# A change to a kernel

A Trainium2 kernel in Tile for eight cores. Each change is traced through the code before it is run; then its result is given, and at the end why.

## The inputs

From the reference program:

~~~python
kernel_name = 'mk_macaron_d1_jaxref_r4_05bff1'
~~~

The reference program's inputs, by name, type and shape, before any split over the cores:

~~~text
L0_attn_x: bfloat16 [2, 2048, 256]
L0_attn_Wp: bfloat16 [256, 40]
L0_attn_bp: bfloat16 [40]
L0_attn_Wv: bfloat16 [256, 256]
L0_attn_Wo: bfloat16 [256, 256]
L0_ffn_attn_nw: bfloat16 [256]
L0_ffn_attn_nb: bfloat16 [256]
L0_ffn_wg: bfloat16 [256, 8]
L0_ffn_inter_w: bfloat16 [8, 256, 1024]
L0_ffn_inter_b: bfloat16 [8, 1024]
L0_ffn_output_w: bfloat16 [8, 1024, 256]
L0_ffn_output_b: bfloat16 [8, 256]
L0_ffn_res_inter_w: bfloat16 [256, 1024]
L0_ffn_res_inter_b: bfloat16 [1024]
L0_ffn_res_output_w: bfloat16 [1024, 256]
L0_ffn_res_output_b: bfloat16 [256]
L0_ffn_res_coef: bfloat16 [256, 2]
~~~

## The kernel

This version passes the check below. Parts that the changes do not touch are left out, as marked.

~~~python
import concourse.bass as bass
import concourse.tile as tile
from concourse import mybir
F32 = mybir.dt.float32
F16 = mybir.dt.float16
BF16 = mybir.dt.bfloat16
I32 = mybir.dt.int32
U32 = mybir.dt.uint32
ALU = mybir.AluOpType
ACT = mybir.ActivationFunctionType
AX = mybir.AxisListType
GROUPS = [list(range(8))]
# ... lines 13 to 21 left out
class Kernel:
    def __init__(self, tc, ins, outs):
        self.tc, self.nc, self.ins, self.out = tc, tc.nc, ins, outs[0]
    def constants(self, cp):
        nc, ins = self.nc, self.ins
# ... lines 27 to 29 left out
        self.wgc = cp.tile([128, 2, 10], BF16, name="wgc_bf")
        self.colb = cp.tile([128, 20], BF16, name="colb")
        def column(lo, n, name, eng):
            src = ins[name][:] if len(ins[name].shape) == 1 else ins[name][0, :]
# ... lines 34 to 41 left out
        def load(name, shape, src, late=False):
            t = cp.tile(shape, BF16, name=name)
            if late:
                late_loads.append((t, src))
            else:
                nc.sync.dma_start(out=t[:], in_=src)
            return t
        def load_late():
            for t, src in late_loads:
                first = t[0:1, 0:1] if len(t.shape) == 2 else t[0:1, 0, 0:1]
                nc.gpsimd.memset(first, 0.0)
                nc.sync.dma_start(out=t[:], in_=src)
        self.load_late = load_late
# ... lines 55 to 61 stand in the diff
        self.rb2 = load("rb2", [1, 256], ins["L0_ffn_res_output_b"].rearrange("(o n) -> o n", o=1), late=True)
        self.wv = load("wv", [128, 2, 256], ins["L0_attn_Wv"].rearrange("(k p) n -> p k n", p=128), late=True)
        self.wp = load("wp", [128, 2, 40], ins["L0_attn_Wp"].rearrange("(k p) n -> p k n", p=128), late=True)
        self.bp = load("bp", [128, 40], ins["L0_attn_bp"][:].partition_broadcast(128), late=True)
        self.wo = load("wo", [128, 2, 256], ins["L0_attn_Wo"].rearrange("(k p) n -> p k n", p=128), late=True)
        ones = cp.tile([128, 128], F32, name="ones")
        nc.gpsimd.memset(ones[:], 1.0)
        def tile(name, shape, dt=F32, fill=None):
            t = cp.tile(shape, dt, name=name)
            if fill is not None:
                nc.gpsimd.memset(t[:], fill)
            return t
        def select(name, dt, op):
            t = tile(name, [128, 128], dt)
            nc.gpsimd.affine_select(out=t[:], in_=ones[:], compare_op=op, fill=0.0, base=0, pattern=[[1, 128]], channel_multiplier=-1)
# ... lines 77 to 82 stand in the diff
        nc.gpsimd.memset(self.epsr[:, 1:2], 1e-17)
        self.onesb = tile("onesb", [1, 128], BF16, fill=1.0)
        ones256 = tile("ones256", [128, 128], fill=1.0 / 256.0)
        self.rev8 = tile("rev8", [128, 8])
        ramp(self.rev8[:], -1, 8, base=8)
        self.id16 = select("id16", F16, ALU.is_equal)
        self.id32 = select("id32", F32, ALU.is_equal)
        self.zero = tile("zero", [32, 128], fill=0.0)
# ... lines 91 to 96 left out
        self.cols = tile("cols", [128, 20])
        self.myrev = tile("myrev", [128, 1])
        self.bw = tile("bw", [128, 10])
        self.gh = tile("gh", [128, 2, 10], F16)
        self.gl = tile("gl", [128, 2, 10], F16)
        gw = tile("gw", [128, 2, 10])
        w32 = tile("w32", [128, 2, 10])
        bcol = tile("bcol", [128, 2, 128])
        self.mpre = tile("mpre", [32, 4, 128], F16)
        self.wcol = tile("wcol", [128, 1])
        io32 = tile("io32", [32, 32])
# ... lines 108 to 128 stand in the diff
            self.upperi = select("upperi", F32, ALU.is_ge)
            nc.gpsimd.memset(self.row[32:33, :], 0.0)
            nc.gpsimd.memset(self.row[32:33, 128:129], 1.0)
            ramp(self.row[0:32, 129:130], 0, 1, mult=128)
            ramp(self.nrow[:, 129:130], 0, 1, mult=-128)
            ramp(self.g1[32:33, :], 1, 512)
            ramp(io32[:], 1, 32)
            ramp(jcol[:], 0, 1, mult=1)
            self.ones16 = tile("ones16", [128, 1], F16, fill=1.0)
            self.upper16 = select("upper16", F16, ALU.is_gt)
        self.constants_late = constants_late
        def constants_attention():
            self.causal = select("causal", F16, ALU.is_ge)
            for d in range(5):
                nc.gpsimd.memset(wf[:, :, (1 << d):(2 << d)], sum(2.0 ** -k for k in range(d + 1, 6)) / 5.0)
# ... lines 144 to 149 stand in the diff
            nc.vector.tensor_copy(self.myrev[:], self.rev8[:, bass.ds(pid, 1)])
        self.setup_routing = setup_routing
        def setup_blocks():
            mp4 = tile("mp4", [32, 4])
            nc.vector.tensor_scalar(out=mp4[:], in0=io32[:, bass.ds(pid * 4, 4)], scalar1=jcol[:], scalar2=None, op0=ALU.is_gt)
            nc.vector.tensor_copy(self.mpre[:], mp4[:].unsqueeze(2).to_broadcast([32, 4, 128]))
        self.setup_blocks = setup_blocks
        def setup_wcol(ps):
            pw = ps.tile([128, 128], F16, name="pw", tag="sm")
            nc.tensor.transpose(pw[:], wf[:].rearrange("p a f -> p (a f)"), self.id16[:])
            nc.vector.tensor_copy(self.wcol[:], pw[:, 0:1])
        self.setup_wcol = setup_wcol
    def stat_tiles(self, sp):
        self.st = sp.tile([128, 4, 6], F32, name="st")
        self.mv = sp.tile([128, 4, 2], F32, name="mv")
        self.sq = sp.tile([128, 2, 4], F32, name="sq")
# ... lines 166 to 182 stand in the diff
        self.nc.scalar.activation(out=z16[:, i, :], in_=xt[:, i, :], func=ACT.Identity, scale=self.rs[:, e, i:i + 1], bias=self.nms[:, i:i + 1])
    def send_z(self, cc, n, z16, i):
        zv = self.zall[n][:, :].rearrange("(r i p) c -> i p r c", i=4, p=128)
        return cc.remote_dma_broadcast_einops(zv[i], z16[:, i, :], remote_sem=self.sems[3 * n], repeat="R p c -> S p R c", exact_deps=True)
    def front(self, sp, pp, cc, xt):
        nc = self.nc
        z16 = sp.tile([128, 4, 256], F16, name="z16")
        xp = pp.tile([128, 2, 512], BF16, name="xp", tag="tr", bufs=2)
# ... lines 191 to 209 stand in the diff
                for k in range(2):
                    nc.tensor.matmul(lg[:, i, :], lhsT=xs[:, k, i * 128:(i + 1) * 128], rhs=g[:, k, :], start=t == 0 and k == 0, stop=t == 1 and k == 1)
        return z16, lg
    def ffn(self, sp, pp, cc, n, xt, z16, lg, emit):
# ... lines 214 to 216 left out
        mv, rs, nms, cols = self.mv, self.rs, self.nms, self.cols
# ... lines 218 to 221 left out
        else:
            nc.vector.tensor_tensor(out=lgs[:], in0=lg[:], in1=self.lx[:], op=ALU.add)
            nc.vector.tensor_tensor(out=lgs[:], in0=lgs[:], in1=rs_all, op=ALU.mult)
        nc.vector.tensor_tensor(out=lgs[:], in0=lgs[:], in1=self.bw[:].unsqueeze(1).to_broadcast([128, 4, 10]), op=ALU.add)
# ... lines 226 to 228 left out
        rev = self.rev8[:].unsqueeze(1).to_broadcast([128, 4, 8])
        mx8 = mx[:, :, 0:1].to_broadcast([128, 4, 8])
        nc.vector.tensor_tensor(out=oh[:], in0=lgs[:, :, 0:8], in1=mx8, op=ALU.is_equal)
        nc.vector.tensor_tensor(out=oh[:], in0=oh[:], in1=rev, op=ALU.mult)
# ... lines 233 to 244 stand in the diff
            for k in range(2):
                nc.tensor.transpose(zt[:, k, i * 128:(i + 1) * 128], z16[:, i, k * 128:(k + 1) * 128], self.id16[:])
        at16 = sp.tile([128, 2, 512], F16, name="at16")
        def affine(dst, src, k, eng):
            if eng is nc.scalar:
# ... lines 250 to 265 stand in the diff
        nc.tensor.transpose(vt[:], vflat, self.id32[:])
        mt = sp.tile([32, 128], F32, name="mt")
        nc.vector.tensor_scalar(out=mt[:], in0=vt[:], scalar1=self.myrev[0:32, :], scalar2=None, op0=ALU.is_equal)
        cum = sp.tile([32, 128], F32, name="cum")
        nc.vector.tensor_tensor_scan(out=cum[:], data0=mt[:], data1=self.zero[:], initial=0.0, op0=ALU.add, op1=ALU.add)
        res1(1)
# ... lines 272 to 277 stand in the diff
        nc.vector.tensor_scalar(out=g1[0:32, :], in0=self.io16[:], scalar1=pb[:, 0:1], scalar2=None, op0=ALU.is_ge)
        nc.vector.tensor_scalar(out=row[0:32, 128:129], in0=pb[:, 0:1], scalar1=-1.0, scalar2=None, op0=ALU.mult)
# ... lines 280 to 282 left out
        tok = sp.tile([128, 4], U32, name="tok")
        junk = sp.tile([128, 128], F16, name="junk")
# ... lines 285 to 291 stand in the diff
                nc.tensor.matmul(sel[:, u, 0:130], lhsT=g1[0:33, c * 128:(c + 1) * 128], rhs=row[0:33, :], start=True, stop=False)
                nc.tensor.matmul(sel[:, u, 0:130], lhsT=g3[:, c * 128:(c + 1) * 128], rhs=nrow[:], start=False, stop=True)
        for h, sel in enumerate(sels):
            for u in range(2):
                c = 2 * h + u
                nc.vector.tensor_scalar(out=junk[:], in0=sel[:, u, 0:128], scalar1=sel[:, u, 128:129], scalar2=None,
                                        op0=ALU.is_le, op1=ALU.add, accum_out=ct[:, c:c + 1])
                nc.vector.tensor_tensor(out=tok[:, c:c + 1], in0=sel[:, u, 129:130], in1=ct[:, c:c + 1], op=ALU.add)
        cc.wait_inc(s_z, self.inc_z, acquire=[zall[:, :]])
# ... lines 301 to 310 stand in the diff
        oho = sp.tile([128, 4, 8], F16, name="oho")
# ... lines 312 to 317 stand in the diff
        def load_half(h):
            xt_ = pp.tile([128, 2, 256], F16, name="xet", tag="tr", bufs=2)
            for u in range(2):
                for k in range(2):
                    nc.tensor.transpose(xt_[:, k, u * 128:(u + 1) * 128], xe[:, 2 * h + u, k * 128:(k + 1) * 128], self.id16[:])
# ... lines 323 to 335 stand in the diff
            nc.tensor.matmul(po[:, c % 2, :], lhsT=he[:, k, c * 128:(c + 1) * 128], rhs=self.ew2[:, k, :], start=k == 0, stop=k == 7)
        def send_y(po, c):
# ... lines 338 to 357 stand in the diff
        nc.vector.tensor_reduce(out=loc[:], in_=lsel[:], axis=AX.X, op=ALU.add)
        sl = sp.tile([128, 4], F32, name="sl")
        nc.vector.tensor_scalar(out=sl[:], in0=vme[:], scalar1=-512.0, scalar2=4096.0, op0=ALU.mult, op1=ALU.add)
        slot = sp.tile([128, 4], U32, name="slot")
        nc.vector.scalar_tensor_tensor(out=slot[:], in0=loc[:], scalar=511.0, in1=sl[:], op0=ALU.min, op1=ALU.add)
        nc.vector.tensor_reduce(out=mx[:, :, 1], in_=lgs[:, :, 8:10], axis=AX.X, op=ALU.max)
        es = sp.tile([128, 4, 10], F32, name="es")
        nc.vector.tensor_tensor(out=es[:, :, 0:8], in0=lgs[:, :, 0:8], in1=mx8, op=ALU.subtract)
        nc.vector.tensor_tensor(out=es[:, :, 8:10], in0=lgs[:, :, 8:10], in1=mx[:, :, 1:2].to_broadcast([128, 4, 2]), op=ALU.subtract)
        po = pp.tile([128, 2, 256], F32, name="po", bufs=2)
        for m in range(8):
            first(1, m)
            if m > 1:
                for t in range(2):
                    step = 2 * (m - 2) + t
# ... lines 373 to 378 left out
        po = pp.tile([128, 2, 256], F32, name="po", bufs=2)
# ... lines 380 to 383 left out
        cc.wait_inc(s_y, inc_y, acquire=[yall[:, :]])
# ... lines 385 to 388 left out
        sm = sp.tile([128, 4, 2], F32, name="sms")
# ... lines 390 to 392 left out
        hc0 = sp.tile([128, 4], F32, name="hc0")
        wm = sp.tile([128, 4], F32, name="wm")
        nc.vector.scalar_tensor_tensor(out=hc0[:], in0=es[:, :, 8], scalar=0.5, in1=sm[:, :, 1], op0=ALU.mult, op1=ALU.mult)
        nc.vector.scalar_tensor_tensor(out=wm[:], in0=es[:, :, 9], scalar=0.5, in1=sm[:, :, 1], op0=ALU.mult, op1=ALU.mult)
        nc.vector.tensor_tensor(out=wm[:], in0=wm[:], in1=sm[:, :, 0], op=ALU.mult)
        nc.vector.scalar_tensor_tensor(out=wm[:], in0=loc[:], scalar=512.0, in1=wm[:], op0=ALU.is_lt, op1=ALU.mult)
        bsc = sp.tile([128, 4, 2], F32, name="bsc")
        nc.vector.tensor_scalar(out=bsc[:, :, 0], in0=rs[:, 0, :], scalar1=0.5, scalar2=1.0, op0=ALU.mult, op1=ALU.add)
        nc.vector.scalar_tensor_tensor(out=bsc[:, :, 1], in0=mv[:, :, 0], scalar=-0.5, in1=rs[:, 0, :], op0=ALU.mult, op1=ALU.mult)
# ... lines 402 to 418 stand in the diff
        nc, snd = self.nc, self.snd
        self.normed(self.h16, xt, i, 0)
        ht = pp.tile([128, 2, 128], F16, name="ht", tag="tr", bufs=2)
        for k in range(2):
# ... lines 423 to 429 stand in the diff
            nc.tensor.matmul(pv[:, 0:256], lhsT=hts[:, k, :], rhs=self.wv[:, k, :], start=k == 0, stop=k == 1)
        return pv
    def lead_end(self, sp, pv, i):
        nc, snd = self.nc, self.snd
        lin = sp.tile([128, 40], F32, name="lin", bufs=2)
        nc.vector.tensor_tensor(out=lin[:], in0=pv[:, 256:296], in1=self.bp[:], op=ALU.add)
        src = pv[:, 0:256].rearrange("p (h d) -> p h d", h=8)
        if i % 2 == 0:
            nc.scalar.activation(out=snd[:, :, i, 0:32], in_=src, func=ACT.Copy)
        else:
            nc.vector.tensor_copy(snd[:, :, i, 0:32], src)
        nc.scalar.activation(out=snd[:, :, i, 33:38], in_=lin[:].rearrange("p (h d) -> p h d", h=8), func=ACT.Tanh, scale=0.5)
    def exchange_heads(self, cc):
        snd = self.snd
        s = self.sems[6]
        inc = cc.remote_dma_broadcast_einops(self.rcv[:].rearrange("p (r i) f -> p r (i f)", r=8), snd[:].rearrange("p s i f -> p s (i f)"),
                                             remote_sem=s, rearrange="R P S F -> S P R F")
        cc.wait_inc(s, inc, acquire=[self.rcv[:]])
# ... lines 448 to 472 stand in the diff
        state, psum = {}, {}
        avs = pp.tile([128, 2, 4, 64], F32, name="av")
        def score(n):
            nb, c = chunks[n]
            b, Q = self.order[nb]
# ... lines 478 to 486 stand in the diff
                mm(s[:, 1, 0:384], q0 + 1, 128)
                mm(s[:, 1, 384:512], q0 + 3, 384)
            elif c == "b":
# ... lines 490 to 508 left out
        def values(n):
# ... lines 510 to 523 left out
            for x, (i, lhs, jj) in enumerate(todo):
                nc.tensor.matmul(av[:, i, 0:33], lhsT=lhs, rhs=rcv[:, 16 * b + jj, 0:33], start=first and x == 0,
                                 stop=final and x == len(todo) - 1, skip_group_check=True)
            if final:
                q0 = 16 * b + 4 * Q
                rc = ppool.tile([128, 4, 1], F32, name="rc")
# ... lines 530 to 544 stand in the diff
                    for m, (x, g) in enumerate(terms):
                        for k in range(2):
# ... lines 547 to 553 stand in the diff
                        nc.tensor.transpose(t[:, k, j * 128:(j + 1) * 128], self.wo[:, j, k * 128:(k + 1) * 128], self.idb[:])
                self.wot = sp.tile([128, 2, 256], BF16, name="wot")
                nc.vector.tensor_copy(self.wot[:], t[:])
            else:
                t = pp.tile([128, 2, 10], F32, name="tp")
                for j in range(2):
                    for m, g in enumerate((self.gh, self.gl)):
                        for k in range(2):
                            nc.tensor.matmul(t[:, j, :], lhsT=self.wot[:, k, j * 128:(j + 1) * 128], rhs=g[:, k, :],
# ... lines 563 to 598 stand in the diff
        s = self.sems[7]
        inc = cc.remote_dma_broadcast_einops(self.cr[:].rearrange("p r i d -> p r (i d)"), self.cs[:].rearrange("p (s i) d -> p s (i d)", s=8),
                                             remote_sem=s, rearrange="R P S F -> S P R F")
# ... lines 602 to 634 stand in the diff
        eng = mybir.EngineType
        order = dict(engines={eng.PE, eng.Activation, eng.DVE, eng.Pool})
        self.order = [(0, 3), (0, 0), (0, 2), (0, 1), (1, 0), (1, 3), (1, 1), (1, 2)]
        with tc.sbuf_pool(name="cp", bufs=1) as cp, tc.sbuf_pool(name="sp", bufs=1) as sp:
            self.zall = [nc.dram_tensor("zall%d" % n, [4096, 256], F16) for n in range(2)]
            self.yall = [nc.dram_tensor("yall%d" % n, [4096, 256], F16) for n in range(2)]
            self.vall = [cp.tile([128, 8, 4], F32, name="vall%d" % n) for n in range(2)]
            self.snd = cp.tile([128, 8, 4, 38], F16, name="snd")
            self.rcv = cp.tile([128, 32, 38], F16, name="rcv")
# ... lines 644 to 651 stand in the diff
            self.xs2 = {}
            every = cp.tile([128, 8, 4, 256], BF16, name="every")
            x1 = cp.tile([128, 4, 256], F32, name="x1")
            x2 = cp.tile([128, 4, 256], F32, name="x2")
            self.h16 = cp.tile([128, 4, 256], F16, name="h16")
            self.l16 = cp.tile([128, 4, 256], F16, name="l16")
            fin = cp.tile([128, 4, 256], BF16, name="fin")
            shared = [a[:, :] for a in self.zall + self.yall] + [v[:] for v in self.vall]
            shared += [self.rcv[:], self.cr[:], every[:]]
            with tc.collective(replica_groups=GROUPS, shared_outs=shared, sems=12) as cc:
# ... lines 662 to 667 stand in the diff
                    z16, lg = self.front(sp, pp, cc, self.xbf)
                    pvs = {}
# ... lines 670 to 695 stand in the diff
                        nc.vector.scalar_tensor_tensor(out=fin[:, i, :], in0=me[:, i, :], scalar=wm[:, i:i + 1], in1=base[:, i, :],
                                                       op0=ALU.mult, op1=ALU.add)
                        s = self.sems[8 + i]
                        inc = cc.remote_dma_broadcast_einops(every[:, :, i, :], fin[:, i, :], remote_sem=s, repeat="R p c -> S p R c")
                        cc.wait_inc(s, inc, acquire=[every[:, :, i, :]])
                        (nc.sync if i % 2 == 0 else nc.scalar).dma_start(out=o[:, i, :, :], in_=every[:, :, i, :])
                    self.ffn(sp, pp, cc, 1, x2, z16, lg, emit1)
def kernel(tc, ins, outs):
    Kernel(tc, ins, outs).run()
~~~

## The check

Each version is built for the chip and then run in the instruction-level simulator with its race detector on. The run must end, and the outputs must be finite and agree with the reference within bounds. A version can fail by a data race, a semaphore race, a deadlock, NaN or inf, wrong values, a read of memory that it has not written, or a refusal by the build. The simulator fills memory that was never written with NaN and refuses most reads of bytes that still belong to an earlier tile. Tile gives a tile its slot at its first write; tiles of one tag take their slots in the order in which the code first writes them, while other ready work may be reordered; a deadlock over slots is found when the kernel is built.

## Change 1, to the kernel above

~~~diff
--- before.py
+++ after.py
@@ -55,7 +55,7 @@
         column(12, 8, "L0_ffn_res_inter_b", nc.sync)
         self.rw1 = load("rw1", [128, 2, 1024], ins["L0_ffn_res_inter_w"].rearrange("(k p) n -> p k n", p=128))
         column(4, 8, "L0_ffn_inter_b", nc.sync)
-        self.ew1 = load("ew1", [128, 2, 1024], ins["L0_ffn_inter_w"].rearrange("o (k p) n -> p (o k) n", p=128))
+        self.ew1 = load("ew1", [128, 2, 1024], ins["L0_ffn_inter_w"].rearrange("o (k p) n -> p (o k) n", p=128), late=True)
         self.ew2 = load("ew2", [128, 8, 256], ins["L0_ffn_output_w"].rearrange("o (k p) n -> p (o k) n", p=128), late=True)
         self.eb2 = load("eb2", [128, 256], ins["L0_ffn_output_b"][0, :].partition_broadcast(128), late=True)
         self.rw2 = load("rw2", [128, 8, 256], ins["L0_ffn_res_output_w"].rearrange("(k p) n -> p k n", p=128), late=True)
@@ -77,6 +77,8 @@
             return t
         def ramp(ap, step, n, base=0, mult=0):
             nc.gpsimd.iota(ap, pattern=[[step, n]], base=base, channel_multiplier=mult, allow_small_or_imprecise_dtypes=True)
+        self.fill = cp.tile([128, 512], BF16, name="fill")
+        nc.vector.memset(self.fill[:], 0.5)
         self.idb = select("idb", BF16, ALU.is_equal)
         self.half = tile("half", [128, 4], fill=-0.5)
         self.epsr = tile("epsr", [128, 2], fill=1e-5)
@@ -108,21 +110,33 @@
         jcol = tile("jcol", [32, 1])
         wf = tile("wf", [128, 4, 32], F16)
         def setup_gate(ps):
-            nc.vector.tensor_copy(self.cols[:, 0:4], self.colb[:, 0:4])
-            nc.vector.tensor_copy(w32[:], self.wgc[:])
-            for k in range(2):
+            def scaled(k):
                 nc.vector.tensor_scalar(out=gw[:, k, :], in0=w32[:, k, :], scalar1=self.cols[:, k:k + 1], scalar2=None, op0=ALU.mult)
+            def shifts(k):
                 nc.vector.tensor_copy(bcol[:, k, :], self.cols[:, 2 + k:3 + k].to_broadcast([128, 128]))
-            pm = ps.tile([128, 10], F32, name="pm", tag="sm")
-            for k in range(2):
-                nc.tensor.matmul(pm[:], lhsT=ones256[:], rhs=gw[:, k, :], start=k == 0, stop=k == 1)
-            pmb = ps.tile([128, 10], F32, name="pmb", tag="po", bufs=2)
-            for k in range(2):
-                nc.tensor.matmul(pmb[:], lhsT=bcol[:, k, :], rhs=w32[:, k, :], start=k == 0, stop=k == 1)
-            nc.vector.tensor_tensor(out=gw[:], in0=gw[:], in1=pm[:].unsqueeze(1).to_broadcast([128, 2, 10]), op=ALU.subtract)
-            nc.vector.tensor_copy(self.gh[:], gw[:])
-            nc.vector.tensor_tensor(out=self.gl[:], in0=gw[:], in1=self.gh[:], op=ALU.subtract)
-            nc.vector.tensor_copy(self.bw[:], pmb[:])
+            def step0():
+                nc.vector.tensor_copy(self.cols[:, 0:4], self.colb[:, 0:4])
+                nc.vector.tensor_copy(w32[:], self.wgc[:])
+            def step1():
+                scaled(0)
+                scaled(1)
+                self.pm = ps.tile([128, 10], F32, name="pm", tag="sm")
+                for k in range(2):
+                    nc.tensor.matmul(self.pm[:], lhsT=ones256[:], rhs=gw[:, k, :], start=k == 0, stop=k == 1)
+            def step2():
+                shifts(0)
+                shifts(1)
+                self.pmb = ps.tile([128, 10], F32, name="pmb", tag="po", bufs=2)
+                for k in range(2):
+                    nc.tensor.matmul(self.pmb[:], lhsT=bcol[:, k, :], rhs=w32[:, k, :], start=k == 0, stop=k == 1)
+                self.spin(2)
+            def step3():
+                nc.vector.tensor_tensor(out=gw[:], in0=gw[:], in1=self.pm[:].unsqueeze(1).to_broadcast([128, 2, 10]), op=ALU.subtract)
+                nc.vector.tensor_copy(self.gh[:], gw[:])
+                nc.vector.tensor_tensor(out=self.gl[:], in0=gw[:], in1=self.gh[:], op=ALU.subtract)
+            def step4():
+                nc.vector.tensor_copy(self.bw[:], self.pmb[:])
+            return step0, step1, step2, step3, step4
         self.setup_gate = setup_gate
         def constants_late():
             self.upper = select("upper", F32, ALU.is_gt)
@@ -144,6 +158,8 @@
             nc.gpsimd.memset(wf[:, :, 0:1], 0.0)
             nc.gpsimd.memset(self.snd[:, :, :, 32:33], 1.0)
             nc.gpsimd.memset(self.kf[:, :, 0:1], 1.0)
+            nc.gpsimd.memset(self.kt[:], 0.0)
+            nc.gpsimd.memset(self.qt[:], 0.0)
         self.constants_attention = constants_attention
         def setup_routing():
             nc.vector.tensor_copy(self.cols[:, 4:20], self.colb[:, 4:20])
@@ -166,17 +182,21 @@
         self.rs = sp.tile([128, 2, 4], F32, name="rs")
         self.nms = sp.tile([128, 4], F32, name="nms")
         self.dum = sp.tile([128, 2], F32, name="dum")
-    def stat(self, xt, i):
-        nc = self.nc
-        nc.vector.bn_stats(out=self.st[:, i, :], in_=xt[:, i, :])
-        nc.vector.bn_aggr(out=self.mv[:, i, :], in_=self.st[:, i, :])
-    def rstd(self, lo, hi, e):
+    def bn(self, xt, i):
+        self.nc.vector.bn_stats(out=self.st[:, i, :], in_=xt[:, i, :])
+    def ag(self, i):
+        self.nc.vector.bn_aggr(out=self.mv[:, i, :], in_=self.st[:, i, :])
+    def eps(self, lo, hi, e):
         nc = self.nc
         nc.vector.tensor_scalar(out=self.sq[:, e, lo:hi], in0=self.mv[:, lo:hi, 1], scalar1=self.epsr[:, e:e + 1], scalar2=None, op0=ALU.add)
-        nc.gpsimd.tensor_tensor(out=self.rs[:, e, lo:hi], in0=self.sq[:, e, lo:hi], in1=self.half[:, lo:hi], op=ALU.pow)
+    def pow(self, lo, hi, e):
+        self.nc.gpsimd.tensor_tensor(out=self.rs[:, e, lo:hi], in0=self.sq[:, e, lo:hi], in1=self.half[:, lo:hi], op=ALU.pow)
     def neg_mean(self, lo, hi, e):
         self.nc.vector.scalar_tensor_tensor(out=self.nms[:, lo:hi], in0=self.mv[:, lo:hi, 0], scalar=-1.0, in1=self.rs[:, e, lo:hi],
                                             op0=ALU.mult, op1=ALU.mult)
+    def spin(self, n, cols=512):
+        for _ in range(n):
+            self.nc.tensor.matmul(self.spun[:, 0:cols], lhsT=self.fill[:, 0:128], rhs=self.fill[:, 0:cols], start=True, stop=True)
     def load_table(self, func):
         self.nc.scalar.activation(out=self.dum[:, 1:2], in_=self.dum[:, 0:1], func=func)
     def normed(self, z16, xt, i, e):
@@ -191,19 +211,44 @@
         for i in range(4):
             for k in range(2):
                 nc.tensor.transpose(xp[:, k, i * 128:(i + 1) * 128], xt[:, i, k * 128:(k + 1) * 128], self.idb[:])
+        self.spin(7)
         xs = sp.tile([128, 2, 512], BF16, name="xs")
-        for i in range(4):
-            self.stat(xt, i)
-            self.rstd(i, i + 1, 1)
-            if i > 0:
-                self.neg_mean(i - 1, i, 1)
-        self.neg_mean(3, 4, 1)
-        for i in range(4):
-            self.normed(z16, xt, i, 1)
-            if i == 1:
-                nc.scalar.activation(out=xs[:], in_=xp[:], func=ACT.Copy)
-        self.inc_z = sum(self.send_z(cc, 0, z16, i) for i in range(3))
-        self.setup_gate(pp)
+        gate = self.setup_gate(pp)
+        bn, ag, eps, nm = self.bn, self.ag, lambda i: self.eps(i, i + 1, 1), lambda i: self.neg_mean(i, i + 1, 1)
+        pw = lambda i: self.pow(i, i + 1, 1)
+        bn(xt, 0)
+        ag(0)
+        bn(xt, 1)
+        eps(0)
+        pw(0)
+        ag(1)
+        bn(xt, 2)
+        eps(1)
+        pw(1)
+        gate[0]()
+        ag(2)
+        gate[1]()
+        eps(2)
+        pw(2)
+        nm(0)
+        self.normed(z16, xt, 0, 1)
+        self.inc_z = self.send_z(cc, 0, z16, 0)
+        bn(xt, 3)
+        gate[2]()
+        ag(3)
+        nm(1)
+        self.normed(z16, xt, 1, 1)
+        nc.scalar.activation(out=xs[:], in_=xp[:], func=ACT.Copy)
+        eps(3)
+        pw(3)
+        self.inc_z += self.send_z(cc, 0, z16, 1)
+        nm(2)
+        self.normed(z16, xt, 2, 1)
+        gate[3]()
+        nm(3)
+        self.normed(z16, xt, 3, 1)
+        gate[4]()
+        self.constants_late()
         lg = pp.tile([128, 4, 10], F32, name="lg", tag="sm")
         for i in range(4):
             for t, g in enumerate((self.gh, self.gl)):
@@ -233,12 +278,10 @@
         vme = sp.tile([128, 4], F32, name="vme")
         nc.vector.tensor_reduce(out=vme[:], in_=oh[:], axis=AX.X, op=ALU.max)
         inc_v = cc.remote_dma_broadcast_einops(vall[:], vme[:], remote_sem=s_v, repeat="R p f -> S p R f")
-        for i in range(3, 4):
+        for i in (2, 3):
             self.inc_z += self.send_z(cc, n, z16, i)
-        self.rstd(0, 4, 0)
         if n == 0:
             self.load_late()
-            self.constants_late()
         cc.wait_inc(s_v, inc_v, acquire=[vall[:]])
         zt = pp.tile([128, 2, 512], F16, name="zt", tag="tr", bufs=2)
         for i in range(4):
@@ -250,16 +293,24 @@
                 nc.scalar.activation(out=dst, in_=src, func=ACT.Identity, scale=cols[:, k:k + 1], bias=cols[:, 2 + k:3 + k])
             else:
                 nc.vector.tensor_scalar(out=dst, in0=src, scalar1=cols[:, k:k + 1], scalar2=cols[:, 2 + k:3 + k], op0=ALU.mult, op1=ALU.add)
+        self.spin(2)
         affine(at16[:, 0, :], zt[:, 0, :], 0, nc.scalar)
         affine(at16[:, 1, :], zt[:, 1, :], 1, nc.vector)
         if n == 0:
             self.setup_routing()
         hr = sp.tile([128, 8, 512], F16, name="hid")
         def res1(m):
-            ph = pp.tile([128, 512], F32, name="ph", bufs=3)
+            ph = pp.tile([128, 512], F32, name="ph", bufs=2)
             for k in range(2):
                 nc.tensor.matmul(ph[:], lhsT=self.rw1[:, k, m * 128:(m + 1) * 128], rhs=at16[:, k, :], start=k == 0, stop=k == 1)
             nc.scalar.activation(out=hr[:, m, :], in_=ph[:], func=ACT.Gelu_apprx_tanh, bias=cols[:, 12 + m:13 + m])
+        pos = [pp.tile([128, 2, 256], F32, name="po", bufs=2) for _ in range(2)]
+        def res2(k):
+            for i in range(4):
+                o = pos[i // 2][:, i % 2, :]
+                if k == 0:
+                    nc.tensor.matmul(o, lhsT=self.onesb[:], rhs=self.rb2[:], start=i % 2 == 0, stop=False, skip_group_check=True)
+                nc.tensor.matmul(o, lhsT=hr[:, k, i * 128:(i + 1) * 128], rhs=self.rw2[:, k, :], start=False, stop=k == 7, skip_group_check=True)
         res1(0)
         vflat = vall[:].rearrange("p r i -> p (r i)")
         vt = pp.tile([32, 128], F32, name="vt", tag="sm")
@@ -272,6 +323,7 @@
         pb = pp.tile([32, 2], F32, name="pb", tag="sm")
         nc.tensor.matmul(pb[:, 0:1], lhsT=self.upper[0:32, 0:32], rhs=cum[:, 127:128], start=True, stop=True)
         nc.tensor.matmul(pb[:, 1:2], lhsT=self.upperi[0:32, 0:32], rhs=cum[:, 127:128], start=True, stop=True)
+        res1(2)
         row, nrow, g1, g3 = self.row, self.nrow, self.g1, self.g3
         nc.gpsimd.tensor_scalar(out=nrow[:, 0:128], in0=cum[:], scalar1=-1.0, scalar2=0.0, op0=ALU.mult, op1=ALU.add)
         nc.vector.tensor_copy(row[0:32, 0:128], cum[:])
@@ -285,7 +337,7 @@
         xe = sp.tile([128, 4, 256], F16, name="xe")
         sels = []
         for h in range(2):
-            sel = pp.tile([128, 2, 256], F32, name="sel", tag="po", bufs=2)
+            sel = pp.tile([128, 2, 256], F32, name="sel", tag="tr", bufs=2)
             sels.append(sel)
             for u in range(2):
                 c = 2 * h + u
@@ -301,10 +353,6 @@
         for c in range(4):
             nc.gpsimd.indirect_dma_start(out=xe[:, c, :], out_offset=None, in_=zall[:, :],
                                          in_offset=bass.IndirectOffsetOnAxis(ap=tok[:, c:c + 1], axis=0))
-        if n == 0:
-            self.constants_attention()
-        for m in range(2, 8):
-            res1(m)
         oha = sp.tile([128, 8, 32], F16, name="oha")
         nc.vector.tensor_tensor(out=oha[:], in0=vflat.unsqueeze(1).to_broadcast([128, 8, 32]),
                                 in1=self.rev8[:].unsqueeze(2).to_broadcast([128, 8, 32]), op=ALU.is_equal)
@@ -312,6 +360,24 @@
         nc.vector.tensor_tensor(out=oho[:], in0=vme[:].unsqueeze(2).to_broadcast([128, 4, 8]), in1=rev, op=ALU.is_equal)
         if n == 0:
             self.setup_blocks()
+        self.eps(0, 4, 0)
+        self.pow(0, 4, 0)
+        if n == 0:
+            self.constants_attention()
+        for m in range(3, 8):
+            res1(m)
+            res2(m - 3)
+        res2(5)
+        pc = pp.tile([32, 8], F32, name="pc", tag="sm")
+        for e in range(8):
+            nc.tensor.matmul(pc[:, e:e + 1], lhsT=oha[:, e, :], rhs=self.ones16[:], start=True, stop=True)
+        res2(6)
+        res2(7)
+        cnt = sp.tile([32, 8], F16, name="cnt")
+        nc.vector.tensor_copy(cnt[:], pc[:])
+        rsv = sp.tile([128, 4, 256], F32, name="rsv")
+        nc.vector.tensor_copy(rsv[:, 0:2, :], pos[0][:])
+        nc.vector.tensor_copy(rsv[:, 2:4, :], pos[1][:])
         ae = sp.tile([128, 2, 512], F16, name="ae")
         he = sp.tile([128, 8, 512], F16, name="hide")
         ye = sp.tile([128, 4, 256], F16, name="ye")
@@ -323,13 +389,15 @@
             sl_ = slice(h * 256, (h + 1) * 256)
             for k in range(2):
                 affine(ae[:, k, sl_], xt_[:, k, :], k, nc.vector)
+        slots = {}
         def first(h, m):
-            ph = pp.tile([128, 512], F32, name="ph", bufs=3)
+            if m % 2 == 0:
+                slots[0] = pp.tile([128, 2, 256], F32, name="pf", tag="ph", bufs=2)
+            ph = slots[0][:, m % 2, :]
             for k in range(2):
-                nc.tensor.matmul(ph[:, 0:256], lhsT=self.ew1[:, k, m * 128:(m + 1) * 128], rhs=ae[:, k, h * 256:(h + 1) * 256],
+                nc.tensor.matmul(ph, lhsT=self.ew1[:, k, m * 128:(m + 1) * 128], rhs=ae[:, k, h * 256:(h + 1) * 256],
                                  start=k == 0, stop=k == 1)
-            nc.scalar.activation(out=he[:, m, h * 256:(h + 1) * 256], in_=ph[:, 0:256], func=ACT.Gelu_apprx_tanh,
-                                 bias=cols[:, 4 + m:5 + m])
+            nc.scalar.activation(out=he[:, m, h * 256:(h + 1) * 256], in_=ph, func=ACT.Gelu_apprx_tanh, bias=cols[:, 4 + m:5 + m])
         yv = yall[:, :].rearrange("(r i p) c -> i p r c", i=4, p=128)
         inc_y = 0
         def second(po, c, k):
@@ -338,20 +406,15 @@
             nc.vector.tensor_tensor(out=ye[:, c, :], in0=po[:, c % 2, :], in1=self.eb2[:], op=ALU.add)
             return cc.remote_dma_broadcast_einops(yv[c], ye[:, c, :], remote_sem=s_y, repeat="R p c -> S p R c", exact_deps=True)
         load_half(0)
+        pl = pp.tile([128, 4, 8], F32, name="pl", tag="sm")
+        for i in range(4):
+            nc.tensor.matmul(pl[:, i, :], lhsT=self.upper16[:], rhs=oho[:, i, :], start=True, stop=False)
+            nc.tensor.matmul(pl[:, i, :], lhsT=self.mpre[:, i, :], rhs=cnt[:], start=False, stop=True)
         for m in range(3):
             first(0, m)
         load_half(1)
         for m in range(3, 8):
             first(0, m)
-        pc = pp.tile([32, 8], F32, name="pc", tag="sm")
-        for e in range(8):
-            nc.tensor.matmul(pc[:, e:e + 1], lhsT=oha[:, e, :], rhs=self.ones16[:], start=True, stop=True)
-        cnt = sp.tile([32, 8], F16, name="cnt")
-        nc.vector.tensor_copy(cnt[:], pc[:])
-        pl = pp.tile([128, 4, 8], F32, name="pl", tag="sm")
-        for i in range(4):
-            nc.tensor.matmul(pl[:, i, :], lhsT=self.upper16[:], rhs=oho[:, i, :], start=True, stop=False)
-            nc.tensor.matmul(pl[:, i, :], lhsT=self.mpre[:, i, :], rhs=cnt[:], start=False, stop=True)
         lsel = sp.tile([128, 4, 8], F32, name="lsel")
         nc.vector.tensor_tensor(out=lsel[:], in0=pl[:], in1=oho[:], op=ALU.mult)
         loc = sp.tile([128, 4], F32, name="loc")
@@ -402,17 +465,10 @@
         base = sp.tile([128, 4, 256], F32, name="base")
         for i in range(4):
             nc.scalar.activation(out=base[:, i, :], in_=xt[:, i, :], func=ACT.Identity, scale=bsc[:, i, 0:1], bias=bsc[:, i, 1:2])
+            nc.vector.scalar_tensor_tensor(out=base[:, i, :], in0=rsv[:, i, :], scalar=hc0[:, i:i + 1], in1=base[:, i, :],
+                                           op0=ALU.mult, op1=ALU.add)
         if n == 0:
             self.setup_wcol(pp)
-        for h in range(2):
-            po = pp.tile([128, 2, 256], F32, name="po", bufs=2)
-            for u in range(2):
-                i = 2 * h + u
-                nc.tensor.matmul(po[:, u, :], lhsT=self.onesb[:], rhs=self.rb2[:], start=True, stop=False)
-                for k in range(8):
-                    nc.tensor.matmul(po[:, u, :], lhsT=hr[:, k, i * 128:(i + 1) * 128], rhs=self.rw2[:, k, :], start=False, stop=k == 7)
-                nc.vector.scalar_tensor_tensor(out=base[:, i, :], in0=po[:, u, :], scalar=hc0[:, i:i + 1], in1=base[:, i, :],
-                                               op0=ALU.mult, op1=ALU.add)
         for i in range(4):
             emit(i, me, wm, base)
     def lead(self, sp, pp, xt, i):
@@ -423,7 +479,7 @@
             nc.tensor.transpose(ht[:, k, :], self.h16[:, i, k * 128:(k + 1) * 128], self.id16[:])
         hts = sp.tile([128, 2, 128], F16, name="hts", bufs=2)
         nc.scalar.activation(out=hts[:], in_=ht[:], func=ACT.Copy)
-        pv = pp.tile([128, 512], F32, name="pv", tag="ph", bufs=3)
+        pv = pp.tile([128, 512], F32, name="pv", tag="ph", bufs=2)
         for k in range(2):
             nc.tensor.matmul(pv[:, 256:296], lhsT=hts[:, k, :], rhs=self.wp[:, k, :], start=k == 0, stop=k == 1)
         for k in range(2):
@@ -448,25 +504,19 @@
     def attend(self, sp, pp, ppool):
         nc, kf, kt, qt, rcv, cs = self.nc, self.kf, self.kt, self.qt, self.rcv, self.cs
         offs = [0, 512, 1024, 896]
-        def features(b):
+        def features(eng, b):
             t = slice(16 * b, 16 * b + 16)
             for d in range(5):
                 w = 1 << d
-                nc.vector.tensor_tensor(out=kf[:, t, w:2 * w], in0=kf[:, t, 0:w],
+                eng.tensor_tensor(out=kf[:, t, w:2 * w], in0=kf[:, t, 0:w],
                                         in1=rcv[:, t, 33 + d:34 + d].to_broadcast([128, 16, w]), op=ALU.mult)
-        def flip(g, pk, slot):
-            j = 2 * g
-            nc.tensor.transpose(pk[0:64, slot, :], kf[:, j:j + 2, :].rearrange("p a f -> p (a f)"), self.id16[:])
-        def keys(g, n, pk, slot):
-            nc.vector.tensor_scalar(out=kt[:, g:g + n, :], in0=pk[0:64, slot:slot + n, :], scalar1=self.wcol[0:64, :], scalar2=None, op0=ALU.mult)
-        def queries(g, n, pk, slot, engines):
-            q2 = qt[:].rearrange("f (g u) t -> f g u t", u=2)
-            for (dst, src), eng in zip((((0, 0), 0), ((32, 1), 32), ((32, 0), 0), ((0, 1), 32)), engines):
-                o, i = q2[dst[0]:dst[0] + 32, g:g + n, dst[1], :], pk[src:src + 32, slot:slot + n, :]
-                if eng is nc.scalar:
-                    nc.scalar.activation(out=o, in_=i, func=ACT.Copy)
-                else:
-                    nc.vector.tensor_copy(o, i)
+        def flip(t0, n, pk):
+            for x in range(n):
+                nc.tensor.transpose(pk[0:32, x, :], kf[:, t0 + x, :], self.id16[:])
+        def take(t0, n, pk, x=0):
+            nc.vector.tensor_copy(qt[0:32, t0:t0 + n, :], pk[0:32, x:x + n, :])
+        def keys(t0, n, eng):
+            eng.tensor_scalar(out=kt[0:32, t0:t0 + n, :], in0=qt[0:32, t0:t0 + n, :], scalar1=self.wcol[0:32, :], scalar2=0.0, op0=ALU.mult, op1=ALU.add)
         chunks = []
         for nb, (b, Q) in enumerate(self.order):
             chunks += [(nb, "a"), (nb, "b")] + [(nb, c) for c in range(0, 4 * Q, 2)]
@@ -478,9 +528,7 @@
             q0 = 16 * b + 4 * Q
             qall = qt[:, q0:q0 + 4, :].rearrange("f j t -> f (j t)")
             def mm(dst, j, lo):
-                g = j % 2
-                nc.tensor.matmul(dst, lhsT=kt[32 * g:32 * g + 32, j // 2, :], rhs=qall[32 * g:32 * g + 32, lo:512],
-                                 start=True, stop=True)
+                nc.tensor.matmul(dst, lhsT=kt[:, j, :], rhs=qall[:, lo:512], start=True, stop=True)
             s = psum[n] = pp.tile([128, 2, 512], F32, name="s", bufs=3)
             if c == "a":
                 mm(s[:, 0, :], q0, 0)
@@ -530,15 +578,18 @@
                 nc.vector.reciprocal(rc[:], av[:, :, 32:33])
                 nc.vector.tensor_tensor(out=cs[:, q0:q0 + 4, :], in0=av[:, :, 0:32], in1=rc[:].to_broadcast([128, 4, 32]), op=ALU.mult)
         def x_logits(step):
-            if step < 2:
-                part = (self.h16, self.l16)[step]
-                t = pp.tile([128, 2, 512], F16, name="tp")
-                for i in range(4):
+            if step < 4:
+                part = (self.h16, self.l16)[step // 2]
+                t = pp.tile([128, 2, 256], F16, name="tp")
+                for u in range(2):
+                    i = 2 * (step % 2) + u
                     for k in range(2):
-                        nc.tensor.transpose(t[:, k, i * 128:(i + 1) * 128], part[:, i, k * 128:(k + 1) * 128], self.id16[:])
-                self.xs2[step] = sp.tile([128, 2, 512], F16, name="xs2%d" % step)
-                nc.vector.tensor_copy(self.xs2[step][:], t[:])
-            elif step == 2:
+                        nc.tensor.transpose(t[:, k, u * 128:(u + 1) * 128], part[:, i, k * 128:(k + 1) * 128], self.id16[:])
+                if step % 2 == 0:
+                    self.xs2[step // 2] = sp.tile([128, 2, 512], F16, name="xs2%d" % (step // 2))
+                lo = 256 * (step % 2)
+                nc.vector.tensor_copy(self.xs2[step // 2][:, :, lo:lo + 256], t[:])
+            elif step == 4:
                 t = pp.tile([128, 4, 10], F32, name="tp")
                 terms = [(self.xs2[0], self.gh), (self.xs2[0], self.gl), (self.xs2[1], self.gh)]
                 for i in range(4):
@@ -547,7 +598,7 @@
                             nc.tensor.matmul(t[:, i, :], lhsT=x[:, k, i * 128:(i + 1) * 128], rhs=g[:, k, :],
                                              start=m == 0 and k == 0, stop=m == 2 and k == 1)
                 nc.vector.tensor_copy(self.lx[:], t[:])
-            elif step == 3:
+            elif step == 5:
                 t = pp.tile([128, 2, 256], BF16, name="tp")
                 for j in range(2):
                     for k in range(2):
@@ -563,36 +614,43 @@
                                              start=m == 0 and k == 0, stop=m == 1 and k == 1)
                 nc.vector.tensor_copy(self.wgh[:], t[:])
                 nc.vector.tensor_tensor(out=self.wgl[:], in0=t[:], in1=self.wgh[:], op=ALU.subtract)
-        features(0)
-        pk0 = pp.tile([128, 8, 128], F16, name="tp")
-        for x, g in enumerate((6, 7, 0, 1, 2, 3, 4, 5)):
-            flip(g, pk0, x)
-        queries(6, 2, pk0, 0, [nc.scalar, nc.scalar, nc.vector, nc.vector])
-        keys(6, 2, pk0, 0)
+        features(nc.vector, 0)
+        pka = pp.tile([128, 4, 512], F16, name="pka", tag="s", bufs=3)
+        pkb = pp.tile([128, 16, 128], F16, name="pkb", tag="s", bufs=3)
+        a4 = pka[:, 0, :].rearrange("p (x t) -> p x t", x=4)
+        flip(12, 4, a4)
+        flip(0, 8, pkb)
+        take(12, 4, a4)
+        keys(12, 4, nc.vector)
         score(0)
+        take(0, 4, pkb)
+        keys(0, 4, nc.vector)
+        pk = pp.tile([128, 8, 128], F16, name="tp")
+        flip(8, 4, pk)
         score(1)
-        keys(0, 6, pk0, 2)
-        queries(0, 6, pk0, 2, [nc.vector] * 4)
-        features(1)
+        steps = {0: lambda: (take(4, 4, pkb, 4), keys(4, 4, nc.vector)), 1: lambda: (take(8, 4, pk), keys(8, 4, nc.vector))}
+        features(nc.gpsimd, 1)
+        tiles = {}
+        def later(x):
+            tiles[x] = pp.tile([128, 8, 128], F16, name="tp")
+            flip(16 + 4 * x, 4, tiles[x])
+            take(16 + 4 * x, 4, tiles[x])
+            keys(16 + 4 * x, 4, nc.gpsimd)
+        for x in range(4):
+            steps[3 + 2 * x] = lambda x=x: later(x)
+        for x in range(7):
+            steps[11 + x] = lambda x=x: x_logits(x)
         N = len(chunks)
-        pk1 = None
         for n in range(N):
             exponent(n)
+            if n in (0, 1):
+                steps[n]()
             if n + 2 < N:
                 score(n + 2)
             if n > 0:
                 values(n - 1)
-            if n == 3:
-                pk1 = pp.tile([128, 8, 128], F16, name="tp")
-            if 3 <= n < 7:
-                flip(8 + 2 * (n - 3), pk1, 2 * (n - 3))
-                flip(9 + 2 * (n - 3), pk1, 2 * (n - 3) + 1)
-            if n == 7:
-                keys(8, 8, pk1, 0)
-            if n == 8:
-                queries(8, 8, pk1, 0, [nc.vector] * 4)
-            if n in (11, 13, 15, 17, 19):
-                x_logits((n - 11) // 2)
+            if n > 1 and n in steps:
+                steps[n]()
         values(N - 1)
     def merge(self, sp, pp, cc, xt, xo):
         nc = self.nc
@@ -602,33 +660,63 @@
         cc.wait_inc(s, inc, acquire=[self.cr[:]])
         z16 = sp.tile([128, 4, 256], F16, name="z16")
         lg = pp.tile([128, 4, 10], F32, name="lg", tag="sm")
-        pos = []
-        for i in range(4):
-            ct_ = sp.tile([128, 2, 4, 32], F16, name="ct_", bufs=2)
+        ctss = []
+        self.spin(6)
+        def turn(i):
+            ct_ = sp.tile([128, 2, 4, 32], F16, name="ct_", bufs=4)
             nc.vector.tensor_copy(ct_[:], self.cr[:, :, i, :].rearrange("p (k r) d -> p k r d", k=2))
             pt = pp.tile([128, 2, 128], F16, name="pt", tag="tr", bufs=2)
             for k in range(2):
                 nc.tensor.transpose(pt[:, k, :], ct_[:, k, :, :].rearrange("p r d -> p (r d)"), self.id16[:])
             cts = sp.tile([128, 2, 128], F16, name="cts", bufs=4)
             nc.scalar.activation(out=cts[:], in_=pt[:], func=ACT.Copy)
-            pos.append((cts, pt))
-        for i in range(4):
-            cts = pos[i][0]
-            po = pp.tile([128, 256], F32, name="pq", tag="ph", bufs=3)
+            ctss.append(cts)
+        def project(i):
+            cts = ctss[i]
+            po = pp.tile([128, 256], F32, name="pq", tag="po", bufs=2)
             for k in range(2):
                 nc.tensor.matmul(po[:], lhsT=cts[:, k, :], rhs=self.wo[:, k, :], start=k == 0, stop=k == 1)
+            nc.vector.tensor_tensor(out=xo[:, i, :], in0=po[:], in1=xt[:, i, :], op=ALU.add)
+        bn, ag, eps, nm = self.bn, self.ag, lambda i: self.eps(i, i + 1, 1), lambda i: self.neg_mean(i, i + 1, 1)
+        pw = lambda i: self.pow(i, i + 1, 1)
+        turn(0)
+        turn(1)
+        project(0)
+        turn(2)
+        bn(xo, 0)
+        project(1)
+        turn(3)
+        ag(0)
+        bn(xo, 1)
+        eps(0)
+        project(2)
+        project(3)
+        ag(1)
+        bn(xo, 2)
+        eps(1)
+        pw(0)
+        pw(1)
+        ag(2)
+        bn(xo, 3)
+        eps(2)
+        ag(3)
+        nm(0)
+        self.normed(z16, xo, 0, 1)
+        self.inc_z = self.send_z(cc, 1, z16, 0)
+        pw(2)
+        eps(3)
+        pw(3)
+        nm(1)
+        self.normed(z16, xo, 1, 1)
+        self.inc_z += self.send_z(cc, 1, z16, 1)
+        for i in (2, 3):
+            nm(i)
+            self.normed(z16, xo, i, 1)
+        for i in range(4):
             for t, g in enumerate((self.wgh, self.wgl)):
                 for k in range(2):
-                    nc.tensor.matmul(lg[:, i, :], lhsT=cts[:, k, :], rhs=g[:, k, :], start=t == 0 and k == 0, stop=t == 1 and k == 1)
-            nc.vector.tensor_tensor(out=xo[:, i, :], in0=po[:], in1=xt[:, i, :], op=ALU.add)
-            self.stat(xo, i)
-            self.rstd(i, i + 1, 1)
-            if i > 0:
-                self.neg_mean(i - 1, i, 1)
-                self.normed(z16, xo, i - 1, 1)
-        self.neg_mean(3, 4, 1)
-        self.normed(z16, xo, 3, 1)
-        self.inc_z = sum(self.send_z(cc, 1, z16, i) for i in range(3))
+                    nc.tensor.matmul(lg[:, i, :], lhsT=ctss[i][:, k, :], rhs=g[:, k, :], start=t == 0 and k == 0, stop=t == 1 and k == 1)
+        self.spin(3)
         return z16, lg
     def run(self):
         nc, tc = self.nc, self.tc
@@ -644,8 +732,8 @@
             self.cs = cp.tile([128, 32, 32], F16, name="cs")
             self.cr = cp.tile([128, 8, 4, 32], F16, name="cr")
             self.kf = cp.tile([128, 32, 32], F16, name="kf")
-            self.kt = cp.tile([64, 16, 128], F16, name="kt")
-            self.qt = cp.tile([64, 32, 128], F16, name="qt")
+            self.kt = cp.tile([128, 32, 128], F16, name="kt")
+            self.qt = cp.tile([128, 32, 128], F16, name="qt")
             self.lx = cp.tile([128, 4, 10], F32, name="lx")
             self.wgh = cp.tile([128, 2, 10], F16, name="wgh")
             self.wgl = cp.tile([128, 2, 10], F16, name="wgl")
@@ -662,6 +750,7 @@
                 self.sems = cc.sems
                 with tc.psum_pool(name="psf0", bufs=1, reuse_waits="tile") as pp, tc.manual_schedule(**order):
                     self.stat_tiles(sp)
+                    self.spun = pp.tile([128, 512], F32, name="spun")
                     self.constants(cp)
                     nc.vector.memset(self.dum[:], 0.0)
                     self.load_table(ACT.Gelu_apprx_tanh)
@@ -670,26 +759,39 @@
                     def emit0(i, me, wm, base):
                         nc.vector.scalar_tensor_tensor(out=x1[:, i, :], in0=me[:, i, :], scalar=wm[:, i:i + 1], in1=base[:, i, :],
                                                        op0=ALU.mult, op1=ALU.add)
-                        self.stat(x1, i)
-                        self.rstd(i, i + 1, 0)
                         if i > 0:
-                            self.neg_mean(i - 1, i, 0)
-                            pvs[i - 1] = self.lead(sp, pp, x1, i - 1)
-                        if i > 1:
-                            self.lead_end(sp, pvs[i - 2], i - 2)
+                            tail(i)
                         if i == 3:
-                            self.neg_mean(3, 4, 0)
-                            pvs[3] = self.lead(sp, pp, x1, 3)
-                            self.lead_end(sp, pvs[2], 2)
-                            self.lead_end(sp, pvs[3], 3)
+                            tail(4)
+                            tail(5)
+                            tail(6)
+                            tail(7)
+                    def tail(x):
+                        for d, f in ((1, stage1), (2, stage2), (3, stage3), (4, stage4)):
+                            if 0 <= x - d < 4:
+                                f(x - d)
+                    def stage1(i):
+                        self.bn(x1, i)
+                        self.ag(i)
+                        self.eps(i, i + 1, 0)
+                        self.pow(i, i + 1, 0)
+                    def stage2(i):
+                        self.neg_mean(i, i + 1, 0)
+                        pvs[i] = self.lead(sp, pp, x1, i)
+                    def stage3(i):
+                        self.lead_end(sp, pvs[i], i)
+                    def stage4(i):
+                        pass
                     self.ffn(sp, pp, cc, 0, self.xbf, z16, lg, emit0)
                     self.exchange_heads(cc)
+                    self.spin(8)
                     nc.gpsimd.tensor_copy(self.h16[:], x1[:])
                     nc.gpsimd.tensor_tensor(out=self.l16[:], in0=x1[:], in1=self.h16[:], op=ALU.subtract)
                 with tc.psum_pool(name="psa", bufs=1, reuse_waits="tile") as pp, tc.sbuf_pool(name="pp", bufs=2) as ppool, tc.manual_schedule(**order):
                     self.attend(sp, pp, ppool)
                     self.load_table(ACT.Gelu_apprx_tanh)
                 with tc.psum_pool(name="psf1", bufs=1, reuse_waits="tile") as pp, tc.manual_schedule(**order):
+                    self.spun = pp.tile([128, 512], F32, name="spun")
                     z16, lg = self.merge(sp, pp, cc, x1, x2)
                     o = self.out.rearrange("b t d -> (b t) d").rearrange("(r i p) d -> p i r d", r=8, p=128)
                     def emit1(i, me, wm, base):
~~~

### Trace

1. The diff, in order.
   - `ew1` becomes a late load.
   - A BF16 `fill` tile, 1 KiB per partition, is memset on DVE.
   - `setup_gate` becomes five steps (tags `sm`, `po`).
   - `constants_attention` zeroes `kt` and `qt`.
   - `stat`/`rstd` become `bn`, `ag`, `eps`, `pow`; `spin` writes `spun`.
   - `front` is interleaved, sends blocks 0 and 1, and calls `constants_late`; `ffn` sends blocks 2 and 3.
   - `ph` goes to 2 buffers, `res2` accumulates early in `pos`, `sel` moves to tag `tr`, and `rsv` holds the result.
   - `pc`/`pl` move up; `first` packs two halves in one bank.
   - `attend` uses 32 feature rows per key tile without pairing, 16 steps and tag `s` for `pka`/`pkb`; `x_logits` has seven steps.
   - `merge` is split into `turn` and `project`; `kt`/`qt` have 128 partitions; `emit0` gets stages.

2. PSUM space. In `psf0`: `spun` 1 bank, `tr` 2, `sm` 1, `po` 2, `ph` 2, total 8. In `psf1` the tags are the same, total 8. In `psa`: `s` is 128x2x512 F32, 4 KiB or 2 banks, times 3 gives 6; `av` 1; `tp` 1; total 8. `pka` (4x512 F16) and `pkb` (16x128 F16) are 4 KiB each and fit `s`. The eight banks the Trainium skill's PSUM page gives are exactly filled.

3. Late `ew1`. `load_late` takes `t[0:1, 0, 0:1]` for a 3-D tile, memsets it and loads. Its only printed reader is `first`, which comes after `load_late` in `ffn`. `rb2` and `rw2` were already late, and `res2` also comes after that call. The bytes have a writer first.

4. Gate and `front`. `gate[0]` fills `cols[:, 0:4]` and `w32`; `gate[1]` scales and writes `pm`; `gate[2]` writes `pmb`; `gate[3]` reads `pm`; `gate[4]` reads `pmb`. `lg` shares the one `sm` slot, but its first write follows `gate[3]`, the last reader of `pm`. For statistics, index 0 runs bn, ag, eps, pw, nm, normed; index 3 runs `bn(xt, 3)`, `ag(3)`, `eps(3)`, `pw(3)`, `nm(3)`, normed. Indices 1 and 2 keep that order too. `fill` is written in `constants` before the first `spin(7)`.

5. Are z increments still complete? `front` sets `inc_z` with block 0 and adds block 1; `ffn` runs `for i in (2, 3)`. Four sends, each once. `merge` assigns from block 0 anew, adds 1, and `ffn` adds 2 and 3. `cc.wait_inc(s_z, self.inc_z, ...)` sees the full sum on `sems[3 * n]`. The count matches four blocks both times.

6. `res2` accumulation. In `pos[0]`, i=0 k=0 issues the bias with start=True, clearing that bank's bits, then accumulates. For i=1 the bias has start=False: its columns 256..511 have clear bits, so it overwrites and sets them; later products add. `pos[1]` does the same for i=2 and 3. The Trainium skill's PSUM page allows this idiom: only the first matmul in the bank clears, and columns are disjoint. The k sequence is 0..4 in the loop with m=3..7, then 5, 6, 7, each after its `res1`. No other start touches these banks; `spin` has its own.

7. Could `po` slots deadlock? The order is `pmb`, `pos[0]`, `pos[1]`, then the two tiles for `second`. `pmb` ends at `gate[4]`; both `pos` tiles end at the `rsv` copies, written ahead of the next `po`. In `psf1` the four `pq` tiles are each read at once. Tag `tr`: `xp`, `zt`, `sel`, `sel`, `xet`, `xet`. `xp` ends with the `xs` copy, `zt` with the affines, and both `sel` with the `tok` instructions. Tag `sm`, after `pm` and `lg`: `vt`, `pb`, `pc`, `pl`, `pw`; `lg` is read into `lgs` before `vt` starts, `pb` is read before `pc` starts, and `cnt` copies `pc` before `pl`. No slot waits on a later reader.

8. Does ACT read half 0 of `pf` while PE writes half 1 of that bank? Such an overlap would be a collision on the chip, but both halves are one tile, and Tile serializes two engines on one bank within a tensor. Group m=0 is complete before m=1's start clears bits, so no partial sum is lost. m=3 finds `slots[0]` from m=2, across `load_half(1)`. That closes it.

9. Stages in `emit0`. i=1: stage1(0). i=2: stage1(1), stage2(0). i=3: tail(3) gives stage1(2), stage2(1), stage3(0); tail(4) gives stage1(3), stage2(2), stage3(1); tail(5) gives stage2(3), stage3(2); tail(6) gives stage3(3). At most two `pv` tiles are live: `pv2` starts after `pv0` was read. Two `ph` slots suffice, and `x1[:, 3]` exists before stage1(3).

10. `eps(0, 4, 0)` now comes later. The `rs[:, 0, :]` that `pow(0, 4, 0)` makes from it is read by `bsc`, after that; inside `ffn`, `mv` is overwritten only in `emit`. Lines 214 to 228 ran before the old `rstd(0, 4, 0)` too, so they could not have needed it in this pass.

11. Attention contents. `kt` and `qt` are zeroed over 128 partitions on Pool, then rows 0..31 written. A K=128 product adds 96 zero rows, not NaN. Chunks: block (0,3) is n=0..7 and N=40. Before `score(0)`, tiles 12..15 are taken and keyed; before `score(2)`, tiles 0..7; before `score(3)`, tiles 8..11. Keys 8, 9 are needed at `score(6)`. Batch 1 starts at n=20, scored in trip 18; `later` runs at 3, 5, 7, 9. `wcol[0:32]` is the first replica of `wf`. Pool's `keys` reads `qt` in SBUF only, so it has no PSUM operand.

12. Slots of `s`: `pka`, `pkb`, s0, s1, s2. s1 needs `pka` free: `take(12, 4, a4)` precedes. s2 needs `pkb` or s0: `steps[0]` takes the second half of `pkb` and `exponent(0)` runs before `score(2)`. Tag `tp`: `pk` is read in `steps[1]`, before `later(0)`. `x_logits` 0..6 run at 11..17; steps 0 to 3 fill both halves of `xs2[0]` and `xs2[1]`, then `lx`, `wot`, `wgh`.

13. `merge`. `cts` has 4 buffers, all kept until the `lg` loop; `pt` is freed by its copy. `bn(xo, 3)` follows `project(3)`, and each `nm` follows its `pw`. Nothing is read early.

14. SBUF grows by about 4 KiB (`kt`), 4 KiB (`rsv`), 1 KiB (`fill`) and under 2 KiB (`ct_`). The printed large tiles stay well under the roughly 208 KiB usable.

15. Weighing: no fault emerged. The riskiest new access is the second half of `pos` started without its own clear, closed by `start=i % 2 == 0` on the bias in the same bank. Residual doubt lies in left-out lines and builder checks on Pool's `tensor_scalar` with a column scalar. The forecast is a pass.

Verdict before the run: it passes the check (chance of passing: 82 in 100).

### Result

The version passed the check.

## Why change 1 passed

A near version read memory that it had not written, or went out of bounds:

~~~text
concourse.bass_interp.WorkerFailure: Worker process crashed during simulation: 2 (exit code 1), 3 (exit code 1), 5 (exit code 1), 6 (exit code 1), 7 (exit code 1), 8 (exit code 1)
Worker 2 raised RuntimeError: Attempt to read data for sbuf tensor rs_129 (id: 27) accessed memory that's uninitialized
(The other workers' errors are in this exception's `raised`, and on stderr.)
~~~

From that version to this one:

~~~diff
--- before.py
+++ after.py
@@ -217,18 +217,36 @@
         bn, ag, eps, nm = self.bn, self.ag, lambda i: self.eps(i, i + 1, 1), lambda i: self.neg_mean(i, i + 1, 1)
         pw = lambda i: self.pow(i, i + 1, 1)
-        for f in (lambda: bn(xt, 0), lambda: ag(0), lambda: bn(xt, 1), lambda: eps(0), lambda: ag(1), lambda: bn(xt, 2), lambda: eps(1),
-                  gate[0], lambda: ag(2), gate[1], lambda: eps(2), lambda: nm(0), lambda: bn(xt, 3), gate[2], lambda: ag(3), lambda: nm(1),
-                  lambda: eps(3), lambda: nm(2), gate[3], lambda: nm(3), gate[4]):
-            f()
-        for i in range(4):
-            self.normed(z16, xt, i, 1)
-            if i == 1:
-                nc.scalar.activation(out=xs[:], in_=xp[:], func=ACT.Copy)
+        bn(xt, 0)
+        ag(0)
+        bn(xt, 1)
+        eps(0)
         pw(0)
+        ag(1)
+        bn(xt, 2)
+        eps(1)
         pw(1)
+        gate[0]()
+        ag(2)
+        gate[1]()
+        eps(2)
         pw(2)
+        nm(0)
+        self.normed(z16, xt, 0, 1)
         self.inc_z = self.send_z(cc, 0, z16, 0)
+        bn(xt, 3)
+        gate[2]()
+        ag(3)
+        nm(1)
+        self.normed(z16, xt, 1, 1)
+        nc.scalar.activation(out=xs[:], in_=xp[:], func=ACT.Copy)
+        eps(3)
         pw(3)
         self.inc_z += self.send_z(cc, 0, z16, 1)
+        nm(2)
+        self.normed(z16, xt, 2, 1)
+        gate[3]()
+        nm(3)
+        self.normed(z16, xt, 3, 1)
+        gate[4]()
         self.constants_late()
         lg = pp.tile([128, 4, 10], F32, name="lg", tag="sm")
@@ -677,7 +695,22 @@
         bn(xo, 2)
         eps(1)
-        nm_order = (lambda: ag(2), lambda: bn(xo, 3), lambda: eps(2), lambda: ag(3), lambda: nm(0), lambda: eps(3), lambda: nm(1), lambda: nm(2), lambda: nm(3))
-        for f in nm_order:
-            f()
+        pw(0)
+        pw(1)
+        ag(2)
+        bn(xo, 3)
+        eps(2)
+        ag(3)
+        nm(0)
+        self.normed(z16, xo, 0, 1)
+        self.inc_z = self.send_z(cc, 1, z16, 0)
+        pw(2)
+        eps(3)
+        pw(3)
+        nm(1)
+        self.normed(z16, xo, 1, 1)
+        self.inc_z += self.send_z(cc, 1, z16, 1)
+        for i in (2, 3):
+            nm(i)
+            self.normed(z16, xo, i, 1)
         for i in range(4):
             for t, g in enumerate((self.wgh, self.wgl)):
@@ -685,12 +718,4 @@
                     nc.tensor.matmul(lg[:, i, :], lhsT=ctss[i][:, k, :], rhs=g[:, k, :], start=t == 0 and k == 0, stop=t == 1 and k == 1)
         self.spin(3)
-        for i in range(4):
-            self.normed(z16, xo, i, 1)
-        pw(0)
-        pw(1)
-        self.inc_z = self.send_z(cc, 1, z16, 0)
-        pw(2)
-        pw(3)
-        self.inc_z += self.send_z(cc, 1, z16, 1)
         return z16, lg
     def run(self):
~~~

The place that the near version broke is the split of the old `rstd` into `eps` and `pow`. The DVE instruction `eps` writes `sq`, the Pool instruction `pow` writes `rs`, and `neg_mean` and `normed` then read `rs`. Tile orders a read after the writes that the code has already written, so each `pw(i)` must stand before `nm(i)` in the code.

In the passing `front`, `pw(0)` precedes `nm(0)` and `self.normed(z16, xt, 0, 1)`. `pw(1)` and `pw(2)` precede `nm(1)` and `nm(2)`, and `pw(3)` follows `eps(3)` and precedes `nm(3)`. `merge` keeps the same order for all four indices.

In the near version's `front`, the loop over lambdas ran `nm(0)` to `nm(3)`, and the four `normed` calls followed, all before `pw(0)`. The first read of `rs[:, 1, 0:1]` therefore had no earlier write. The message says so of that tile: `sbuf tensor rs_129` "accessed memory that's uninitialized". It names no instruction; the reader is likely `nm(0)` in `front`. `merge` had the same inversion, but by then `front` would have filled `rs[:, 1, :]`, so those reads would be stale rather than unwritten (not run).

The rule comes from the code's order together with the message.

On a chip. No chip run of this version is shown, and a pass in the simulator leaves that open.

The trace in hindsight. The forecast was right. Step 4 decided it, listing for index 0 "bn, ag, eps, pw, nm, normed" and checking index 3, while indices 1 and 2 were only asserted; the code bears them out. Step 13 adds "each `nm` follows its `pw`" for `merge`. One count in step 1 is false: it gives `attend` 16 steps, but the code fills `steps` at 0, 1, 3, 5, 7, 9 and 11 to 17, which is 13; nothing later rests on it. Step 7's list for tag `tr` leaves out `ht` and `pt`, each of which is copied out at once. The order of N=40 chunks, eight PSUM banks in each pool and four z sends per pass recount correctly. Step 10 rested on left-out lines, and step 14 did not form a full total. The weighing named the shared bank of `pos` as riskiest; the near run shows the order of `pw` and `nm` was the sharper edge. The run settles the doubt on Pool's `tensor_scalar` for the build and simulator only.

To carry over. When a helper that computes and then finishes a value is split into two calls and interleaved by hand, check for every index that the finishing write stands in the code before the first reader, in each function that uses it.
